# A change to a kernel

A Trainium2 kernel in raw Bass. Each change is traced through the code before it is run; then its result is given, and at the end why.

## The inputs

The reference program's inputs, by name, type and shape:

~~~text
x: float32 [128, 32, 128]
ctx_1024: float32 [128, 257, 128]
mask_BxS2_bf1: bool [128, 257]
L0_xattn_ln1_s: float32 [128]
L0_xattn_ln1_b: float32 [128]
L0_xattn_lnc_s: float32 [128]
L0_xattn_lnc_b: float32 [128]
L0_xattn_Wq: float32 [128, 1024]
L0_xattn_Wkv: float32 [128, 2048]
L0_xattn_null_kv: float32 [2, 64]
L0_xattn_Wo: float32 [1024, 128]
L0_xattn_lno_s: float32 [128]
L0_xattn_lno_b: float32 [128]
L0_attn_Wqkv: float32 [384, 128]
L0_attn_bqkv: float32 [384]
L0_attn_Wout: float32 [128, 128]
L0_attn_bout: float32 [128]
L0_attn_proj: float32 [16, 8, 64]
L0_ffn_w_gate: int32 [384, 128]
L0_ffn_w_up: int32 [384, 128]
L0_ffn_w_down: int32 [128, 384]
L1_xattn_Wq: float32 [128, 128]
L1_xattn_bq: float32 [128]
L1_xattn_Wk: float32 [128, 128]
L1_xattn_bk: float32 [128]
L1_xattn_Wv: float32 [128, 128]
L1_xattn_bv: float32 [128]
L1_xattn_Wo: float32 [128, 128]
L1_xattn_bo: float32 [128]
L1_attn_Wq: float32 [256, 128]
L1_attn_Wkv_down: float32 [64, 128]
L1_attn_Wk_up: float32 [256, 64]
L1_attn_Wv_up: float32 [256, 64]
L1_attn_Wo: float32 [128, 256]
L1_ffn_router_w: float32 [128, 16]
L1_ffn_router_b: float32 [16]
L1_ffn_w_gate: float32 [16, 128, 176]
L1_ffn_w_up: float32 [16, 128, 176]
L1_ffn_w_down: float32 [16, 176, 128]
L1_ffn_sw_gate: float32 [128, 176]
L1_ffn_sw_up: float32 [128, 176]
L1_ffn_sw_down: float32 [176, 128]
L2_xattn_W_kv: float32 [128, 256]
L2_xattn_b_kv: float32 [256]
L2_xattn_W_o: float32 [128, 128]
L2_xattn_b_o: float32 [128]
L2_attn_w_q: float32 [128, 128]
L2_attn_w_k: float32 [128, 32]
L2_attn_w_v: float32 [128, 32]
L2_attn_w_o: float32 [128, 128]
L2_ffn_gate_w: float32 [6, 128]
L2_ffn_gate_b: float32 [6]
L2_ffn_ew1: float32 [6, 128, 128]
L2_ffn_ew2: float32 [6, 128, 128]
L2_ffn_ew3: float32 [6, 128, 128]
L2_ffn_fc1: float32 [128, 128]
L2_ffn_fc2: float32 [128, 128]
L2_ffn_fc3: float32 [128, 128]
L3_xattn_wq: float32 [128, 128]
L3_xattn_bq: float32 [128]
L3_xattn_wk: float32 [128, 128]
L3_xattn_bk: float32 [128]
L3_xattn_wv: float32 [128, 128]
L3_xattn_bv: float32 [128]
L3_attn_Wq: float32 [128, 128]
L3_attn_Wk: float32 [128, 128]
L3_attn_Wv: float32 [128, 128]
L3_attn_Wo: float32 [128, 128]
L3_ffn_centroids: float32 [64, 128]
L3_ffn_expert_biases: float32 [64]
L3_ffn_Ws_up: float32 [128, 64]
L3_ffn_Ws_down: float32 [64, 128]
L3_ffn_W_up: float32 [64, 128, 64]
L3_ffn_W_down: float32 [64, 64, 128]
~~~

## The kernel

This version passes the check below. Parts that the changes do not touch are left out, as marked.

~~~python
from contextlib import ExitStack
import numpy as np
import concourse.bass as bass
from concourse import mybir
F32 = mybir.dt.float32
BF16 = mybir.dt.bfloat16
U8 = mybir.dt.uint8
U32 = mybir.dt.uint32
I32 = mybir.dt.int32
ALU = mybir.AluOpType
ACT = mybir.ActivationFunctionType
X_AXIS = mybir.AxisListType.X
P = 128
BATCH, SEQ, KEYS = 128, 32, 257
TILES = BATCH * SEQ // P
# ... lines 16 to 26 left out
        self.sem = sem
# ... lines 28 to 32 left out
        self.sem, self.base, self.per, self.first, self.last = signal.sem, signal.count, per, first, last
# ... lines 34 to 36 left out
    def at(self, i, n):
        return i * self.per + (self.base + self.first + n)
# ... lines 39 to 48 left out
    def link(self, ins):
        self.n += 1
        ins.then_inc(self.c.sem, 1)
        self.eng.wait_ge(self.c.sem, self.c.before(self.n) if self.i is None else self.c.at(self.i, self.n))
# ... lines 53 to 93 left out
    out, at, parts = {}, 0, []
# ... lines 95 to 100 left out
SCRATCH = 17200
class Core:
    def __init__(self, nc, ctx, dram):
        self.nc, self.ctx, self.dram = nc, ctx, dram
        self.loads = []
        self.stage_no = 0
        self.X_spare = self.sb("x_tokens", [P, TILES + 2, P])
        self.X = self.X_spare[:, 1:TILES + 2, :]
        self.const = self.sb("consts", [P, CONST.shape[1]])
        self.psum = ctx.enter_context(nc.psum_tensor("psum_banks", [P, 8, 512], F32))
        self.bank = [self.psum[:, b, :] for b in range(8)]
        self.stat = self.sb("ln_stat", [P, 6])
        self.meanvar = self.sb("ln_meanvar", [P, 2])
        self.vareps = self.sb("ln_vareps", [P, 1])
        self.rstd = self.sb("ln_rstd", [P, 1])
        self.rstd_first = self.sb("ln_rstd_first", [P, 1])
        self.rstd_second = self.sb("ln_rstd_second", [P, 1])
        self.ln_eps6 = self.sb("ln_eps6", [P, 1])
        self.minus_half = self.sb("minus_half", [P, 32])
        self.ln_eps = self.sb("ln_eps", [P, 1])
        self.xn = self.sb("x_normed", [P, P])
        self.xnT = self.sb("x_normed_T", [P, P])
        self.carrier = self.sb("wait_carrier", [P, 1])
        self.zero4 = self.sb("zero4", [P, 4])
        self.mask_in = self.sb("mask_in", [P, KEYS], U8)
        self.mask_bias = self.sb("mask_bias", [P, KEYS])
        self.out_meanvar = self.sb("out_meanvar", [P, 2])
        self.out_vareps = self.sb("out_vareps", [P, 1])
        self.out_stat = self.sb("out_stat", [P, 6])
        self.out_rstd = self.sb("out_rstd", [P, 1])
        self.top_at = self.sb("route_top_at", [P, 8], U32)
        self.shift_T = self.sb("shift_T", [P, 2, P], BF16)
        self.shift_high = self.sb("shift_high", [P, 16], BF16)
# ... lines 134 to 139 stand in the diff
    def scratch(self, shapes):
        out, at = {}, 0
        for name, shape in shapes.items():
            n = int(np.prod(shape[1:]))
            t = self.area[0:shape[0], at:at + n]
            if len(shape) == 3:
                t = t.rearrange("p (a b) -> p a b", a=shape[1])
            if len(shape) == 4:
# ... lines 148 to 154 stand in the diff
            self.signals[name] = Signal(self.ctx.enter_context(self.nc.semaphore(name)))
        return self.signals[name]
    def plain_sig(self, name):
        s = Signal(self.ctx.enter_context(self.nc.semaphore(name)))
        s.count = 0
        return s
# ... lines 161 to 163 left out
    def load(self, name, shape, src=None, dt=F32):
        t = self.sb("w_" + name, shape, dt)
        self.loads.append((self.stage_no, t, self.dram[name] if src is None else src))
        return t
    def rows(self, name, n):
        t = self.sb("r_" + name, [P, n])
        self.loads.append((self.stage_no, t, self.dram[name].partition_broadcast(P)))
        return t
    def column(self, name):
        t = self.sb("c_" + name, [P, 1])
        self.loads.append((self.stage_no, t, self.dram[name].rearrange("(p a) -> p a", a=1)))
        return t
class Norm:
# ... lines 177 to 188 left out
    def dve_stats(self, dve, chain, i):
        k = self.k
        chain.link(dve.bn_stats(k.stat[:, :], k.X[:, self.tile(i), :]))
        dve.memset(k.carrier[:, :], 0.0)
        dve.bn_aggr(k.meanvar[:, :], k.stat[:, :]).then_inc(self.var.sem, 1)
    def pool(self, pool, i):
        k = self.k
        pool.wait_ge(self.var.sem, self.count(self.var, i))
        pool.tensor_tensor(k.vareps[:, :], k.meanvar[:, 1:2], k.ln_eps[:, :], ALU.add).then_inc(self.pool_step.sem, 1)
# ... lines 198 to 225 left out
class Plan:
    def __init__(self, loop, peel, end, step, first=-1):
        self.loop, self.peel, self.end, self.step, self.first = loop, peel, end, step, first
    def run(self, eng, one):
        for r in range(self.first, self.loop):
            one(Round(self, Tile(self, None, r)))
        with eng.Fori(0, (self.peel - self.loop) // self.step) as i:
            for r in range(self.step):
                one(Round(self, Tile(self, i, self.loop + r)))
        for r in range(self.peel, self.end):
            one(Round(self, Tile(self, None, r)))
class Tile:
    def __init__(self, plan, i, o):
        self.plan, self.i, self.o = plan, i, o
    def __add__(self, n):
        return Tile(self.plan, self.i, self.o + n)
# ... lines 242 to 244 left out
    def index(self, per=1, n=0):
        return self.o * per + n if self.i is None else self.i * (self.plan.step * per) + (self.o * per + n)
    def known(self, below):
        return self.i is not None or self.o < below
class Round:
    def __init__(self, plan, t):
        self.t = t
        r = plan.loop if t.i is not None else t.o
        self.third, self.after, self.coming, self.own, self.turned, self.ended, self.left = (
            0 <= r + d < TILES for d in (3, 2, 1, 0, -1, -2, -3))
class PerTile:
    def __init__(self, signal, per, beyond=0):
        self.sem, self.base, self.per = signal.sem, signal.count, per
        signal.count += per * TILES + beyond
    def at(self, t, n):
        return t.index(self.per, self.base + n)
class PerPair:
    def __init__(self, signal, per, tiles):
        self.sem, self.base, self.per = signal.sem, signal.count, per
        signal.count += per * tiles
    def at(self, t):
        n = self.base + self.per * (t.o // 2 + 1)
        return n if t.i is None else t.i * self.per + n
class Steps:
    def __init__(self, signal, plan, names):
        self.sem, self.plan, self.names = signal.sem, plan, lambda r: names(Round(plan, Tile(plan, None, r)))
        self.first, n = {}, signal.count
        for r in range(plan.first, plan.end):
            self.first[r] = n
            n += len(self.names(r))
        self.per = len(self.names(plan.loop))
        signal.count = n
    def at(self, r, name, done=1):
        if r.i is None:
            return self.first[r.o] + self.names(r.o).index(name) + done
        at = self.first[self.plan.loop] + self.per * (r.o - self.plan.loop) + self.names(self.plan.loop).index(name) + done
        return r.i * (self.plan.step * self.per) + at
class Once:
    def __init__(self, signal, n):
        self.sem, self.base, self.n = signal.sem, signal.count, n
# ... lines 285 to 295 stand in the diff
    def chain_steps(has):
        return ["high", "rest", "middle"] * has.turned + ["stats"] * has.coming + ["sums"] * has.ended
    written, read = (Steps(k.sig(n), plan, misc_steps) for n in ("misc_written", "misc_read"))
    chain = Steps(k.sig("vector_step"), plan, chain_steps)
    loaded = [PerPair(k.sig(f"slot{n}_loaded"), 16, TILES // 2 + 1 - n) for n in range(2)]
    freed = PerTile(k.sig("slot_freed"), 1)
    var, rstd, xn, pool_step = (PerTile(k.sig(n), 1) for n in ("ln_var_ready", "ln_rstd_ready", "xn_ready", "pool_ln_step"))
    k_written, k_read = PerTile(k.sig("k_written"), 4), PerTile(k.sig("k_read"), 4)
    v_written, v_read = PerTile(k.sig("v_written"), 4), PerTile(k.sig("v_read"), 4)
    q_ready = PerTile(k.sig("q_ready"), 2)
    scores_written, max_ready = PerTile(k.sig("scores_written"), 8), PerTile(k.sig("max_ready"), 8)
    turned_written, exp_ready = PerTile(k.sig("probs_T_written"), 8), PerTile(k.sig("exp_ready"), 8)
    last_scores, last_probs = PerTile(k.sig("last_scores"), 1), PerTile(k.sig("last_probs"), 1)
    parts_ready, vl_ready = PerTile(k.sig("shift_parts"), 1), PerTile(k.sig("vl_ready"), 1)
    last_key_kept, pv_done = PerTile(k.sig("last_key_kept"), 1), PerTile(k.sig("pv_done"), 4)
# ... lines 311 to 316 stand in the diff
    wq = k.load(q_w, [P, P]) if has_q else None
    bq = k.column(q_b) if has_q else None
    wk, bk = k.load(k_w, [P, P]), k.column(k_b)
    wv = k.load(v_w, [P, P])
    bv_col, bv_row = k.column(v_b), (k.rows(v_b, P) if relu else None)
    wo = k.load(o_w, [P, P]) if has_o else None
    bo = k.rows(o_b, P) if has_o else None
    ctx, kT, vS, pT, qT, qbd = (a[n] for n in ("ctx", "kT", "vS", "pT", "qT", "qbd"))
# ... lines 325 to 331 left out
    keys_of = ctx.rearrange("p n (b m) -> p n b m", b=NB)
    kT_of = kT.rearrange("p n (b m) -> p n b m", b=NB)
    parts = negm.rearrange("p n (t e b) -> p n t e b", t=4, e=4)
    ctx4 = k.dram["ctx4"]
# ... lines 336 to 343 left out
    def sp(sp):
        for n in range(2):
            sp.dma_start(ctx[:, n, :], ctx4[n]).then_inc(loaded[n].sem, 16)
        def one(r):
            if r.own:
                sp.wait_ge(v_written.sem, v_written.at(r.t, 4))
                sp.sem_inc(freed.sem, 1)
                if r.t.known(TILES - 1):
                    sp.dma_start(ctx[:, r.t.odd, :], ctx4[(r.t + 2).index()]).then_inc(loaded[r.t.odd].sem, 16)
        plan.run(sp, one)
        for n in range(2):
            sp.wait_ge(loaded[n].sem, loaded[n].at(Tile(plan, None, TILES - n)))
    def pool(pool):
        def spread(t, b):
# ... lines 358 to 363 stand in the diff
                pool.wait_ge(var.sem, var.at(t, 1))
                pool.tensor_tensor(k.vareps[:, :], k.meanvar[:, 1:2], k.ln_eps[:, :], ALU.add).then_inc(pool_step.sem, 1)
                pool.wait_ge(pool_step.sem, pool_step.at(t, 1))
# ... lines 367 to 376 left out
            if r.ended:
# ... lines 378 to 385 left out
                    ins = pool.tensor_tensor(halves[:, n], by_lane[:, n, :, 0:2], by_lane[:, n, :, 2:4], ALU.add)
                ins.then_inc(lane_step.sem, 1)
                pool.wait_ge(lane_step.sem, lane_step.at(t, 2))
# ... lines 389 to 394 stand in the diff
                pool.wait_ge(read.sem, read.at(r.t, "q" if has_q else "x"))
                pool.tensor_tensor(last_keys[:, :].rearrange("p (b t) -> p b t", b=NB), bc(keys_of[:, t.odd, :, KEYS - 1], 2, 4),
                                   bc(k.zero4[:, :], 1, NB), ALU.add).then_inc(last_key_kept.sem, 1)
# ... lines 398 to 400 left out
        plan.run(pool, one)
# ... lines 402 to 529 left out
    def act(act):
        rectified = ACT.Relu if relu else ACT.Identity
        def one(r):
            for s in range(8):
# ... lines 534 to 560 left out
                if s % 2 == 0:
# ... lines 562 to 567 left out
                    if there and not relu:
# ... lines 569 to 578 left out
        plan.run(act, one)
    def dve(dve):
        def link(ins, r, name):
            ins.then_inc(chain.sem, 1)
            dve.wait_ge(chain.sem, chain.at(r.t, name))
# ... lines 584 to 596 left out
        def residual(r):
            x = k.X[:, (r.t + -3).index(), :]
# ... lines 599 to 601 left out
                return
            dve.tensor_tensor(tmp[:, :], M[:, 0:P], bo[:, :], ALU.add).then_inc(read.sem, 1)
            dve.wait_ge(read.sem, read.at(r.t, "out"))
            if relu:
# ... lines 606 to 612 stand in the diff
                    t = r.t + -2
                    dve.wait_ge(pv_done.sem, pv_done.at(t, 4))
                    dve.wait_ge(lanes_ready.sem, lanes_ready.at(t, 0))
                    dve.tensor_tensor(heads[:, 1, :], SUM[:, :], lane_mask, ALU.mult).then_inc(sum_read.sem, 1)
# ... lines 617 to 625 left out
                if s == 1 and r.coming:
                    link(dve.bn_stats(k.stat[:, :], k.X[:, (r.t + 1).index(), :]), r, "stats")
# ... lines 628 to 633 left out
                if s == 2 and r.coming:
# ... lines 635 to 637 left out
                    dve.tensor_scalar(k.xn[:, :], k.X[:, (r.t + 1).index(), :], k.meanvar[:, 0:1], k.rstd[:, 0:1],
                                      ALU.subtract, ALU.mult).then_inc(xn.sem, 1)
                if s == 3 and r.own:
                    dve.wait_ge(written.sem, written.at(r.t, "vlast"))
                    dve.wait_ge(vl_ready.sem, vl_ready.at(r.t, 0))
                    if relu:
# ... lines 644 to 647 left out
                if relu and s % 2 == 0:
# ... lines 649 to 656 left out
                if s == 6 and r.ended:
                    t = r.t + -2
                    dve.wait_ge(lanes_ready.sem, lanes_ready.at(t, 1))
# ... lines 660 to 665 stand in the diff
        dve.memset(last_p[:, :], 0.0)
        dve.memset(vl[:, :], 0.0)
        dve.tensor_copy(lane_mask.rearrange("p (b j q) -> p b j q", b=NB, j=4), bc(bc(k.c("lane"), 1, NB), 3, SEQ))
# ... lines 669 to 672 left out
        plan.run(dve, one)
    return {"sync": sp, "pool": pool, "tensor": pe, "scalar": act, "vector": dve}
def cross_buffers(k):
    return k.scratch({"ctx": [P, 2, NB * KEYS], "kT": [P, 2, NB * KEYS], "vS": [P, 2, NB * 256], "pT": [P, 2, 1024],
# ... lines 677 to 700 left out
def self_attention(k, kind, s):
    nt, hd = (2, 32) if kind == "L1" else (4, 8)
    D, E, T, O, SUM, A, MID, OUT = k.bank[0], k.bank[1], k.bank[2], k.bank[3:5], k.bank[4], k.bank[5], k.bank[6], k.bank[7]
    plan = Plan(2, TILES - 4, TILES + 2, 2, -3) if kind == "L2" else Plan(1, TILES - 3, TILES + 1, 2, -3)
    def chain_steps(has):
        if kind == "L1":
            return (["max"] * has.own + ["stats"] * has.third + ["rs", "rr"] * has.own)
        if kind == "L2":
            return (["cos", "sin", "low", "high"] * has.coming + ["stats"] * has.third + ["rr", "w"] * has.turned
                    + ["ms"] * has.after)
        return (["E"] * has.own + ["rr", "w"] * has.turned + ["R", "max"] * has.own + ["stats"] * has.third)
    chain = Steps(k.sig("vector_step"), plan, chain_steps)
    var, rstd, xn, pool_step = (PerTile(k.sig(n), 1) for n in ("ln_var_ready", "ln_rstd_ready", "xn_ready", "pool_ln_step"))
    xT_written, xT_read, qkv_written, qkv_read, mid_written = (
        PerTile(k.sig(n), 1) for n in ("xT_written", "xT_read", "qkv_written", "qkv_read", "mid_written"))
    mid_read = PerTile(k.sig("mid_read"), 1) if kind != "L3" else None
    operands, vm_ready, scores_written, scores_read, probs_ready = (
        PerTile(k.sig(n), 1) for n in ("operands_ready", "vm_ready", "scores_written", "scores_read", "probs_ready"))
    spread = PerTile(k.sig("operands_spread"), 1) if kind != "L1" else None
    turned_written, turned_read, pv_done, heads_read, out_written, out_read = (
        PerTile(k.sig(n), 1) for n in ("probs_T_written", "probs_T_read", "pv_done", "heads_read", "out_written", "out_read"))
# ... lines 722 to 749 left out
    def pool(pool):
        def normal(t):
            pool.wait_ge(var.sem, var.at(t, 1))
            pool.tensor_tensor(k.vareps[:, :], k.meanvar[:, 1:2], k.ln_eps[:, :], ALU.add).then_inc(pool_step.sem, 1)
# ... lines 754 to 1028 left out
        def link(ins, r, name):
            ins.then_inc(chain.sem, 1)
            dve.wait_ge(chain.sem, chain.at(r.t, name))
# ... lines 1032 to 1180 left out
def null_key_attention(k):
# ... lines 1182 to 1215 left out
    plan = Plan(1, TILES - 2, TILES + 1, 1, -2)
# ... lines 1217 to 1229 left out
    written, read = (Steps(k.sig(n), plan, misc_steps) for n in ("misc_written", "misc_read"))
    chain = Steps(k.sig("vector_step"), plan, chain_steps)
# ... lines 1232 to 1240 left out
        PerTile(k.sig(n), 1) for n in ("null_left_ready", "out_var_ready", "out_pool_step", "out_rstd_ready"))
# ... lines 1242 to 1247 left out
    def sp(sp):
        for b in range(NB):
            sp.dma_start(a["slots"][:, b, :], k.dram["ctx_rows"][0, b]).then_inc(loaded[b].sem, 16)
# ... lines 1251 to 1253 left out
        def load(t, b):
            sp.wait_ge(z_ready.sem, z_ready.at(t + -1, b + 1))
            sp.dma_start(a["slots"][:, b, :], k.dram["ctx_rows"][t.index(), b]).then_inc(loaded[b].sem, 16)
        def one(r):
            if r.own:
# ... lines 1259 to 1263 left out
                for t in range(4):
                    sp.dma_start(a["zn"][4 * t:4 * t + 4, :], last_values[r.t.index(), :, t]).then_inc(zn_loaded.sem, 16)
# ... lines 1266 to 1270 left out
        for b in range(NB):
            sp.wait_ge(loaded[b].sem, loaded[b].at(Tile(plan, None, TILES if b < 2 else TILES - 1), 16))
# ... lines 1273 to 1294 left out
            def link(ins, n):
                ins.then_inc(x_pool.sem, 1)
                pool.wait_ge(x_pool.sem, x_pool.at(t, n))
# ... lines 1298 to 1539 left out
        def link(ins, r, name):
            ins.then_inc(chain.sem, 1)
            dve.wait_ge(chain.sem, chain.at(r.t, name))
# ... lines 1543 to 1702 left out
def linear_attention(k):
# ... lines 1704 to 1725 left out
    written, read = Once(k.sig("misc_written"), order), Once(k.sig("misc_read"), order)
    var, pool_step, rstd, xn, biased = (
        Once(k.sig(n), TILES) for n in ("ln_var_ready", "pool_ln_step", "ln_rstd_ready", "xn_ready", "bias_added"))
# ... lines 1729 to 1734 left out
    link_sem = Once(k.sig("vector_step"), 4 + 3 * TILES)
    def pool(pool):
        for t in range(TILES + 1):
            if there(t):
                pool.wait_ge(var.sem, var.at(t + 1))
                pool.tensor_tensor(k.vareps[:, :], k.meanvar[:, 1:2], k.ln_eps[:, :], ALU.add).then_inc(pool_step.sem, 1)
                pool.wait_ge(pool_step.sem, pool_step.at(t + 1))
                pool.tensor_tensor(k.rstd[:, :], k.vareps[:, :], k.minus_half[:, 0:1], ALU.pow).then_inc(rstd.sem, 1)
            if t:
                pool.wait_ge(xn.sem, xn.at(t))
                pool.tensor_tensor(k.X[:, t - 1, :], k.X[:, t - 1, :], bo[:, :], ALU.add).then_inc(biased.sem, 1)
# ... lines 1746 to 1857 left out
    def dve(dve):
        done = 0
        def link(ins):
            nonlocal done
            done += 1
            ins.then_inc(link_sem.sem, 1)
            dve.wait_ge(link_sem.sem, link_sem.at(done))
# ... lines 1865 to 1895 left out
        def add_out(t):
            dve.wait_ge(biased.sem, biased.at(t + 1))
            dve.wait_ge(written.sem, written.at(events["out", t]))
            dve.tensor_tensor(k.X[:, t, :], k.X[:, t, :], M[:, OUT_AT], ALU.add).then_inc(read.sem, 1)
# ... lines 1900 to 1927 left out
        assert done == link_sem.n, (done, link_sem.n)
# ... lines 1929 to 1937 left out
def feed_forward(k, kind, up_w, down_w, fb, router=None, router_b=None):
    norm = Norm(k)
    if kind == "L0":
        groups = [(192, g * 384, g * 192, None) for g in range(2)]
    elif kind == "L1":
        groups = [(176, g * 352, g * 176, g if g < MOE1_EXPERTS else None) for g in range(MOE1_EXPERTS + 1)]
    elif kind == "L2":
        groups = [(128, g * 256, g * 128, g if g < MOE2_EXPERTS else None) for g in range(MOE2_EXPERTS + 1)]
    else:
        groups = [(512, g * 512, g * 512, 8 * g) for g in range(8)] + [(64, 4096, 4096, None)]
# ... lines 1948 to 1952 left out
    G, NQ = len(groups), len(quads)
# ... lines 1954 to 1956 left out
    plan, turned, done = [], 0, 0
# ... lines 1958 to 2087 left out
    def dve(dve):
# ... lines 2089 to 2192 left out
        with dve.Fori(0, TILES) as i:
# ... lines 2194 to 2227 left out
            for g in range(COUNTS_AT + 2, G):
                fw, c0, h0, e = groups[g]
# ... lines 2230 to 2240 left out
def routed_by_slots(k):
    E, W, H, C = MOE1_EXPERTS, 2 * MOE1_WIDTH, MOE1_WIDTH // 2, CAPACITY
    CT, CHUNKS = 8, TILES // 8
    SLOTS = E * C
    a = k.scratch({
        "xn": [P, TILES, P], "xnT": [P, TILES, P], "rows": [P, 4, 3 * P], "xT": [P, 2, 3 * P], "gate": [P, 2, 512],
# ... lines 2247 to 2255 stand in the diff
    both = lambda t: t.rearrange("p (n t) -> p n t", n=2)
    by_expert = lambda t: t.rearrange("p (t e) -> p t e", e=E)
# ... lines 2258 to 2265 stand in the diff
    groups = TILES // 4
    units = [(E, 4 * g, 4) for g in range(groups)]
    for e in range(E):
        units += [(e, 5 * e, 3), (e, 5 * e + 3, 2)]
# ... lines 2270 to 2276 stand in the diff
        Once(k.sig(n), CHUNKS) for n in ("logits_ready", "logits_shifted", "route_exp", "selected", "counts_written", "counts_read",
                                         "pairs_placed"))
    scattered, in_slots = Once(k.plain_sig("rows_scattered"), 16 * 2 * TILES), [Once(k.sig(f"slot{b}_loaded"), 16 * -(-(NU - groups - b) // 4))
                                                                       for b in range(4)]
    rows_used, turned, taken = (Once(k.sig(n), NU - groups) for n in ("rows_turned", "rows_T_written", "rows_T_read"))
    up_done, gate_done, h_done = (Once(k.sig(n), 2 * NU) for n in ("up_written", "gate_ready", "hidden_ready"))
# ... lines 2283 to 2289 stand in the diff
    def tiles_of(c):
        return range(CT * c, CT * c + CT)
    def sp(sp):
        def load(u):
            n, (e, j, m) = u - groups, units[u]
# ... lines 2295 to 2298 left out
        def store(u):
            n, (e, j, m) = u - groups, units[u]
# ... lines 2301 to 2304 left out
        for u in range(groups, groups + 3):
            load(u)
        for u in range(groups, NU):
# ... lines 2308 to 2312 left out
    def pool(pool):
        def root(c):
            pool.wait_ge(var.sem, var.at(c + 1))
            pool.tensor_tensor(a["ve"], a["mv"][:, :, 1], k.ln_eps[:, 0:1].to_broadcast([P, CT]), ALU.add).then_inc(pool_step.sem, 1)
            pool.wait_ge(pool_step.sem, pool_step.at(c + 1))
            pool.tensor_tensor(a["rstd"], a["ve"], k.minus_half[:, 0:CT], ALU.pow).then_inc(rstd.sem, 1)
        def scatter(c):
            pool.wait_ge(placed.sem, placed.at(c + 1))
            for t in tiles_of(c):
                for n in range(2):
                    pool.indirect_dma_start(xs, bass.IndirectOffsetOnAxis(ap=put_no[:, n, t:t + 1], axis=0), a["xn"][:, t, :], None
# ... lines 2324 to 2326 left out
        for c in range(CHUNKS):
            if c + 1 < CHUNKS:
                root(c + 1)
            scatter(c)
        y_read(pool, groups - 1)
        y_read(pool, NU - 1)
# ... lines 2333 to 2342 stand in the diff
            if g >= 2:
                pe.wait_ge(xT_read.sem, xT_read.at(g - 1))
            for j in range(4):
                mm = pe.transpose(XT[g % 2][:, j * P:(j + 1) * P], a["xn"][:, 4 * g + j, :], k.c("ident"))
# ... lines 2347 to 2354 left out
        def count(c):
# ... lines 2356 to 2360 left out
            pe.matmul(LOGITS, k.c("ones"), bc(a["carry"], 1, CT), start=False, stop=True, skip_group_check=True
                      ).then_inc(counted.sem, 1)
        def turn_rows(u):
            n, (e, j, m) = u - groups, units[u]
# ... lines 2365 to 2370 left out
        def ups(u, half):
# ... lines 2372 to 2374 left out
            if not shared(u) and half == 0:
                pe.wait_ge(taken.sem, taken.at(u - groups + 1))
            x = a["xnT"][:, j:j + 4, :].rearrange("p t c -> p (t c)") if shared(u) else a["xT"][:, (u - groups) % 2, 0:m * P]
# ... lines 2378 to 2396 left out
        pe.wait_ge(counts_read.sem, counts_read.at(CHUNKS))
# ... lines 2398 to 2432 left out
    def dve(dve):
        done = 0
        def link(ins):
            nonlocal done
            done += 1
            ins.then_inc(link_sem.sem, 1)
            dve.wait_ge(link_sem.sem, link_sem.at(done))
# ... lines 2440 to 2479 left out
        def place(c):
# ... lines 2481 to 2483 left out
            dve.tensor_tensor(a["carry"], a["carry"], a["sum"], ALU.add)
            dve.tensor_tensor(tmp, oh, bc(LOGITS, 1, 2), ALU.mult).then_inc(counts_read.sem, 1)
            dve.wait_ge(counts_read.sem, counts_read.at(c + 1))
            link(dve.tensor_reduce(pos, tmp, X_AXIS, ALU.add))
            dve.tensor_scalar(inside, pos, float(C), None, ALU.is_lt)
            link(dve.tensor_scalar(read, pos, float(C - 1), None, ALU.min))
            dve.scalar_tensor_tensor(a["slot"], a["code"], -float(C), a["pos"], ALU.mult, ALU.add)
            link(dve.scalar_tensor_tensor(a["read"], a["code"], -float(C), a["read"], ALU.mult, ALU.add))
            link(dve.tensor_tensor(slot, slot, pair_no[:, :, cols], ALU.subtract))
            link(dve.tensor_tensor(slot, slot, inside, ALU.mult))
            link(dve.tensor_tensor(slot, slot, pair_no[:, :, cols], ALU.add))
            dve.tensor_tensor(weights[:, :, cols], w, inside, ALU.mult)
            dve.tensor_scalar(get_no[:, :, cols], read, float(SLOTS), None, ALU.add)
            dve.tensor_scalar(put_no[:, :, cols], slot, float(SLOTS), None, ALU.add).then_inc(placed.sem, 1)
# ... lines 2498 to 2504 left out
        def take_rows(u):
            n, (e, j, m) = u - groups, units[u]
# ... lines 2507 to 2510 left out
        def add_shared(u):
            x = k.X[:, 4 * u:4 * u + 4, :].rearrange("p t d -> p (t d)")
# ... lines 2513 to 2515 left out
        link(dve.memset(a["carry"], 0.0))
        stats(0)
        for c in range(CHUNKS):
            normalised(c)
            if c + 1 < CHUNKS:
# ... lines 2521 to 2524 left out
        for u in range(NU + 1):
            if u < NU:
                hidden(u, 0)
            if u + 1 < NU and not shared(u + 1):
                take_rows(u + 1)
            if u < NU:
# ... lines 2531 to 2543 stand in the diff
def routed_by_features(k, kind, up_w, down_w, router, router_b):
    E = {"L2": MOE2_EXPERTS, "L3": MOE3_EXPERTS}[kind]
    C = {"L2": MOE2_EXPERTS + 1, "L3": MOE3_EXPERTS // 2 + 1}[kind]
# ... lines 2547 to 2549 left out
    CT, CHUNKS, G = 8, TILES // 8, TILES // 4
# ... lines 2551 to 2558 left out
    a = k.scratch({
        "xn": [P, 2 * CT, P], "xnT": [P, 2 * CT, P], "wb": [P, 12, 512], "route": [P, 4, CT * E], "wT": [E, 2, 512], "gate": [P, 3, 512], "h": [P, 3, 512],
        "stat": [P, CT, 6], "mv": [P, CT, 2], "ve": [P, CT], "rstd": [P, CT], "best": [P, CT, TOP], "top": [P, 2 * CT],
        "code": [P, 2 * CT], "w": [P, 2 * CT], "s": [P, CT]})
# ... lines 2563 to 2565 left out
    table = k.dram["route_T"]
    n_route = CT * E
    logits_sb, ex, t1, weights = (a["route"][:, n, :].rearrange("p (t e) -> p t e", t=CT) for n in range(4))
    flat = lambda n: a["route"][:, n, :]
    by_tile = lambda t: t.rearrange("p (n t) -> p n t", n=2)
    top, code, w = (by_tile(a[n]) for n in ("top", "code", "w"))
# ... lines 2572 to 2577 left out
        at = (2 * c + o) * P if gated else c * P
        return up[:, at:at + rows(c)]
    STEPS, MULS = (1 + 17, G * (C - 1)) if gated else (1 + 9, 0)
    link_sem = Once(k.sig("vector_step"), STEPS * CHUNKS + MULS)
    var, pool_step, rstd = (Once(k.sig(n), CHUNKS) for n in ("ln_var_ready", "pool_ln_step", "ln_rstd_ready"))
    xn, xT_written, xT_read = (Once(k.sig(n), G) for n in ("xn_ready", "xT_written", "xT_read"))
    logits, shifted, exp_ready, chosen, turned, taken = (
        Once(k.sig(n), CHUNKS) for n in ("logits_ready", "logits_shifted", "route_exp", "selected", "weights_turned", "weights_taken"))
    stored = [Once(k.sig(f"weights_stored_{c}"), 16) for c in range(CHUNKS)]
    per_load = 16 if gated else 32
    spread = [Once(k.sig(f"weights_spread_{b}"), per_load * len(range(b, G * NQ, 3))) for b in range(3)]
    up_done, gate_done, h_done, down_done = (
        Once(k.sig(n), NU) for n in ("up_written", "gate_ready", "hidden_ready", "down_used"))
# ... lines 2591 to 2611 left out
    def pool(pool):
        for c in range(CHUNKS):
            pool.wait_ge(var.sem, var.at(c + 1))
            pool.tensor_tensor(a["ve"], a["mv"][:, :, 1], k.ln_eps[:, 0:1].to_broadcast([P, CT]), ALU.add).then_inc(pool_step.sem, 1)
# ... lines 2616 to 2708 left out
    def dve(dve):
        done = 0
        def link(ins):
            nonlocal done
            done += 1
            ins.then_inc(link_sem.sem, 1)
            dve.wait_ge(link_sem.sem, link_sem.at(done))
# ... lines 2716 to 2745 left out
        def best_two(c):
# ... lines 2747 to 2768 left out
            dve.tensor_tensor(weights, weights, logits_sb, ALU.add).then_inc(chosen.sem, 1)
        def best_eight(c):
# ... lines 2771 to 2803 left out
            dve.tensor_tensor(weights, t1, bc(a["s"], 2, E), ALU.mult).then_inc(chosen.sem, 1)
# ... lines 2805 to 2856 left out
        assert done == link_sem.n, (kind, done, link_sem.n)
    return {"sync": sp, "pool": pool, "tensor": pe, "scalar": act, "vector": dve}
def by_features(k, kind, up_w, down_w, router=None, router_b=None):
    E = {"L0": 0, "L2": MOE2_EXPERTS, "L3": MOE3_EXPERTS}[kind]
    C = {"L0": 3, "L2": MOE2_EXPERTS + 1, "L3": MOE3_EXPERTS // 2 + 1}[kind]
    gated, routed, TOP = kind != "L3", router is not None, 8
    CT, CHUNKS, G = 8, TILES // 8, TILES // 4
# ... lines 2864 to 2886 left out
    logits_sb, ex, t1, weights = (a["wb"][:, n, 0:n_route].rearrange("p (t e) -> p t e", t=CT) for n in range(4)) if routed else (None,) * 4
    flat = lambda n: a["wb"][:, n, 0:n_route]
    by_tile = lambda t: t.rearrange("p (n t) -> p n t", n=2)
    top, code, w = (by_tile(a[n]) for n in ("top", "code", "w"))
# ... lines 2891 to 2897 left out
        at = {"L0": (o * C + c) * P, "L2": (2 * c + o) * P, "L3": c * P}[kind]
        return up[:, at:at + rows(c)]
    STEPS = {"L0": 1, "L2": 1 + 17, "L3": 1 + 9}[kind]
    FIRST = {"L0": 1, "L2": 0, "L3": 0}[kind]
    MULS = G * (C - 1) if kind == "L2" else 0
    link_sem = Once(k.sig("vector_step"), STEPS * CHUNKS + FIRST + MULS)
# ... lines 2904 to 2912 left out
        Once(k.sig(n), NU) for n in ("up_written", "gate_ready", "hidden_ready", "down_used"))
# ... lines 2914 to 2938 left out
    def pool(pool):
        for c in range(CHUNKS):
            pool.wait_ge(var.sem, var.at(c + 1))
            pool.tensor_tensor(a["ve"], a["mv"][:, :, 1], k.ln_eps[:, 0:1].to_broadcast([P, CT]), ALU.add).then_inc(pool_step.sem, 1)
            pool.wait_ge(pool_step.sem, pool_step.at(c + 1))
            pool.tensor_tensor(a["rstd"], a["ve"], k.minus_half[:, 0:CT], ALU.pow).then_inc(rstd.sem, 1)
    def pe(pe):
# ... lines 2946 to 2986 left out
        if routed:
# ... lines 2988 to 2994 left out
            pe.wait_ge(taken.sem, taken.at(CHUNKS))
# ... lines 2996 to 3042 left out
    def dve(dve):
        done = 0
        def link(ins):
            nonlocal done
            done += 1
            ins.then_inc(link_sem.sem, 1)
            dve.wait_ge(link_sem.sem, link_sem.at(done))
# ... lines 3050 to 3080 left out
        def best_two(c):
# ... lines 3082 to 3098 left out
            dve.tensor_tensor(weights, weights, logits_sb, ALU.add).then_inc(chosen.sem, 1)
        def best_eight(c):
# ... lines 3101 to 3115 left out
            dve.tensor_tensor(weights, t1, bc(a["s"], 2, E), ALU.mult).then_inc(chosen.sem, 1)
# ... lines 3117 to 3146 left out
        else:
            for c in range(CHUNKS):
                normalised(c)
                if c + 1 < CHUNKS:
# ... lines 3151 to 3153 left out
        for u in range(NU):
            g, c = units[u]
            ahead, odd = g // 2 + 1, g % 2
            if not routed and c == 0 and ahead < CHUNKS:
                normalised(ahead, 4 * odd, 4)
            hidden(u)
            if not routed and c == 1 and odd and ahead + 1 < CHUNKS:
# ... lines 3161 to 3164 left out
        assert done == link_sem.n, (kind, done, link_sem.n)
    return {"sync": sp, "pool": pool, "tensor": pe, "scalar": act, "vector": dve}
STAGES = ["L0_xattn", "L0_attn", "L0_ffn", "L1_xattn", "L1_attn", "L1_ffn", "L2_xattn", "L2_attn", "L2_ffn", "L3_xattn", "L3_attn", "L3_ffn"]
def perceiver(nc, dram, out):
    with ExitStack() as ctx:
        k = Core(nc, ctx, dram)
        shared = cross_buffers(k)
        fb = ffn_buffers(k)
        k.rows_cleared = ctx.enter_context(nc.semaphore("rows_cleared"))
        stages = []
        for n, name in enumerate(STAGES):
            k.stage_no = n
            if name == "L1_xattn":
                stages.append(cross_attention(k, "L1_xattn_Wq", "L1_xattn_bq", "L1_xattn_Wk", "L1_xattn_bk",
                                              "L1_xattn_Wv", "L1_xattn_bv", "L1_xattn_Wo", "L1_xattn_bo", True, shared))
# ... lines 3180 to 3189 left out
            if name == "L2_ffn":
                stages.append(routed_by_features(k, "L2", "L2_ffn_up", "L2_ffn_down", "L2_ffn_gate_w", "L2_ffn_gate_b"))
            if name == "L3_ffn":
# ... lines 3193 to 3199 stand in the diff
        weights = [ctx.enter_context(nc.semaphore(f"weights_in_{n}")) for n in range(len(stages))]
        x_in = ctx.enter_context(nc.semaphore("x_in"))
        primed = ctx.enter_context(nc.semaphore("primed"))
        stage_done = ctx.enter_context(nc.semaphore("stage_done"))
        stored = ctx.enter_context(nc.semaphore("stored"))
        counts = [16 * sum(1 for l in k.loads if l[0] == n) for n in range(len(stages))]
        block = ctx.enter_context(nc.Block())
# ... lines 3207 to 3209 left out
        def run(eng, which):
            for n, st in enumerate(stages):
                if counts[n]:
                    eng.wait_ge(weights[n], counts[n])
# ... lines 3214 to 3217 left out
        def _(sp):
            sp.dma_start(k.X[:, 0:TILES, :], dram["x"]).then_inc(x_in, 16)
            sp.dma_start(k.const[:, :], dram["const"]).then_inc(x_in, 16)
            for n, dst, src in k.loads:
                shape = dst.shape
                sp.dma_start(dst[(slice(None),) * len(shape)], src).then_inc(weights[n], 16)
            for n in range(10):
                sp.dma_start(dram["expert_rows"][1024 * n:1024 * (n + 1)].rearrange("(p j) d -> p (j d)", p=P),
                             dram["ctx4"][TILES, :, 0:1024]).then_inc(k.rows_cleared, 16)
            start(sp)
            run(sp, "sync")
            sp.dma_start(out, k.X[:, 0:TILES, :]).then_inc(stored, 16)
            sp.wait_ge(stored, 16)
        @block.gpsimd
        def _(pool):
            pool.memset(k.minus_half[:, :], -0.5)
            pool.memset(k.ln_eps[:, :], 1e-5)
            pool.memset(k.ln_eps6[:, :], 1e-6)
            pool.memset(k.zero4[:, :], 0.0)
            pool.memset(k.X[:, TILES, :], 0.0)
# ... lines 3238 to 3320 left out
def kernel(**inputs):
# ... lines 3322 to 3325 left out
    arrays, dram = {}, {}
    for name, v in lay_out(inputs).items():
        arrays[f"in_{name}"] = v
        dram[name] = nc.dram_tensor(f"in_{name}", v.shape, _mybir.dt.from_np(v.dtype), kind="ExternalInput").ap()
    dram["last_values"] = nc.dram_tensor("last_values", (TILES, NB, 4, 512), F32, kind="Internal").ap()
    dram["route_T"] = nc.dram_tensor("route_T", (64, TILES * P), F32, kind="Internal").ap()
    dram["expert_rows"] = nc.dram_tensor("expert_rows", (18432, P), F32, kind="Internal").ap()
    dram["expert_out"] = nc.dram_tensor("expert_out", (10240, P), F32, kind="Internal").ap()
# ... lines 3334 to 3337 left out
~~~

## The check

Each version is built for the chip and then run in the instruction-level simulator with its race detector on. The run must end, and the outputs must be finite and agree with the reference within bounds. A version can fail by a data race, a semaphore race, a deadlock, NaN or inf, wrong values, a read of memory that it has not written, or a refusal by the build. The simulator fills memory that was never written with NaN and refuses most reads of bytes that still belong to an earlier tile.

## Change 1, to the kernel above

~~~diff
--- before.py
+++ after.py
@@ -134,6 +134,11 @@
         self.shift_middle = self.sb("shift_middle", [P, 16], BF16)
         self.own_batch = self.sb("own_batch", [P, NB], BF16)
         self.area = self.sb("scratch", [P, SCRATCH])
+        self.rows_came = self.area[:, SCRATCH - 4 * P:SCRATCH].rearrange("p (t d) -> p t d", t=2)
+        self.rows_at = self.sb("rows_at", [P, 2, 2], U32)
+        self.pair_weights = self.area[:, SCRATCH - 6 * P:SCRATCH - 6 * P + 2 * TILES]
+        self.row_weights = self.area[:, SCRATCH - 5 * P:SCRATCH - 5 * P + 4].rearrange("p (t n) -> p t n", t=2)
+        self.get_at = self.sb("slots_read", [P, 2 * TILES], U32)
         self.signals = {}
     def sb(self, name, shape, dt=F32):
         return self.ctx.enter_context(self.nc.sbuf_tensor(name, shape, dt))
@@ -148,7 +153,7 @@
                 t = t.rearrange("p (a b c) -> p a b c", a=shape[1], b=shape[2])
             out[name] = t
             at += n
-        assert at <= SCRATCH, at
+        assert at <= (SCRATCH - 6 * P if "ctx" in shapes or "carry" in shapes else SCRATCH), at
         return out
     def sig(self, name):
         if name not in self.signals:
@@ -285,11 +290,11 @@
         signal.count += n
     def at(self, n):
         return self.base + n
-def cross_attention(k, q_w, q_b, k_w, k_b, v_w, v_b, o_w, o_b, relu, a):
+def cross_attention(k, q_w, q_b, k_w, k_b, v_w, v_b, o_w, o_b, relu, a, completes=False):
     has_q, has_o = q_w is not None, o_w is not None
     S, W, KV, PV, SUM, M = (k.psum[:, 0:2, 0:KEYS], k.psum[:, 2:4, 0:2 * P], k.bank[4], k.bank[5], k.bank[6], k.bank[7])
     LAG = 3
-    plan = Plan(3, TILES - 1, TILES + 3, 2)
+    plan = Plan(3, TILES - 3 if completes else TILES - 1, TILES + 3, 2)
     def misc_steps(has):
         return (["out"] * has.left + ["turned"] * has.turned + ["vlast"] * has.own + ["x"] * has.coming
                 + ["q"] * (has.coming and has_q))
@@ -311,6 +316,10 @@
     pv_read, sum_read = PerTile(k.sig("pv_read"), 1), PerTile(k.sig("sum_read"), 1)
     lane_step, lanes_ready = PerTile(k.sig("lane_step"), 2), PerTile(k.sig("lanes_ready"), 1)
     out_normed, heads_ready = PerTile(k.sig("out_normed"), 1), PerTile(k.sig("heads_ready"), 1)
+    if completes:
+        rows_set, rows_came, completed = PerTile(k.sig("rows_set"), 1), PerTile(k.plain_sig("rows_came"), 32), PerTile(
+            k.sig("rows_added"), 2)
+        get_no, pair_weights = (t.rearrange("p (n t) -> p n t", n=2) for t in (k.get_at[:, :], k.pair_weights))
     cleared = k.sig("cleared")
     cleared.count += 1
     all_clear = cleared.count
@@ -358,6 +367,14 @@
             pool.tensor_tensor(qbd[:, t.odd, b * P:(b + 2) * P].rearrange("p (b j q) -> p b j q", b=2, j=4),
                                bc(qT[:, 32 * b:32 * b + 64].rearrange("p (b q) -> p b q", b=2), 2, 4),
                                bc(bc(k.c("lane_scaled"), 1, 2), 3, SEQ), ALU.mult).then_inc(q_ready.sem, 1)
+        def gather(t):
+            u = t + -2
+            pool.wait_ge(rows_set.sem, rows_set.at(u, 1))
+            pool.wait_ge(completed.sem, completed.at(u + -1, 0))
+            for n in range(2):
+                pool.indirect_dma_start(k.rows_came[:, t.odd, n * P:(n + 1) * P], None, k.dram["expert_out"],
+                                        bass.IndirectOffsetOnAxis(ap=k.rows_at[:, t.odd, n:n + 1], axis=0)
+                                        ).then_inc(rows_came.sem, 16)
         def one(r):
             if r.coming:
                 t = r.t + 1
@@ -389,6 +406,8 @@
                 pool.wait_ge(out_normed.sem, out_normed.at(t, 0))
                 pool.tensor_tensor(lanes.rearrange("p n (b q) -> p n b q", b=NB), halves[:, :, :, 0], halves[:, :, :, 1], ALU.add
                                    ).then_inc(lanes_ready.sem, 1)
+            if completes and r.third:
+                gather(r.t + 3)
             if r.coming:
                 t = r.t + 1
                 pool.wait_ge(loaded[t.odd].sem, loaded[t.odd].at(t))
@@ -606,7 +625,20 @@
                 dve.scalar_tensor_tensor(out=x, in0=tmp[:, :], scalar=0.0, in1=x, op0=ALU.max, op1=ALU.add)
             else:
                 dve.tensor_tensor(x, x, tmp[:, :], ALU.add)
+        def set_rows(t):
+            dve.tensor_copy(k.row_weights[:, t.odd, :], pair_weights[:, :, t.index()])
+            dve.tensor_copy(k.rows_at[:, t.odd, :], get_no[:, :, t.index()]).then_inc(rows_set.sem, 1)
+        def add_rows(t):
+            u, x = t + -2, k.X[:, t.index(), :]
+            dve.wait_ge(rows_set.sem, rows_set.at(u, 1))
+            dve.wait_ge(rows_came.sem, rows_came.at(u, 32))
+            for n in range(2):
+                dve.scalar_tensor_tensor(x, k.rows_came[:, t.odd, n * P:(n + 1) * P], k.row_weights[:, t.odd, n:n + 1], x,
+                                         ALU.mult, ALU.add).then_inc(completed.sem, 1)
+                dve.wait_ge(completed.sem, completed.at(u, n + 1))
         def one(r):
+            if completes and r.third:
+                set_rows(r.t + 3)
             for s in range(8):
                 b, h = divmod(s, 2)
                 if s == 4 and r.ended:
@@ -660,6 +692,8 @@
                     link(dve.reciprocal(out_sum[:, 1, :], lanes[:, 1, :]), r, "sums")
                     dve.wait_ge(heads_ready.sem, heads_ready.at(t, 0))
                     dve.tensor_tensor(out_sum[:, 0, :], lanes[:, 0, :], out_sum[:, 1, :], ALU.mult).then_inc(out_normed.sem, 1)
+            if completes and r.after and r.own:
+                add_rows(r.t + 2)
         if relu:
             dve.tensor_scalar(neg_bv[:, :], bv_row[:, :], -1.0, None, ALU.mult)
         dve.memset(negm[:, :, :], 0.0)
@@ -2247,9 +2281,9 @@
         "h": [P, 4, 512], "y": [P, 2, 3 * P], "lg": [P, CT * E], "pr": [P, CT * E], "t": [P, 2 * CT * E], "oh": [P, 2 * CT * E],
         "sel": [P, CT * E], "carry": [P, E], "sum": [P, E], "stat": [P, CT, 6], "mv": [P, CT, 2], "ve": [P, CT], "rstd": [P, CT],
         "nm": [P, CT], "rs": [P, CT], "top": [P, 2 * CT], "code": [P, 2 * CT], "w": [P, 2 * CT], "pos": [P, 2 * CT],
-        "inside": [P, 2 * CT], "slot": [P, 2 * CT], "read": [P, 2 * CT], "weights": [P, 2 * TILES]})
-    put_at, get_at = k.sb("slots_written", [P, 2 * TILES], U32), k.sb("slots_read", [P, 2 * TILES], U32)
-    gathered = k.area[:, 0:2 * TILES * P].rearrange("p (t n d) -> p t n d", t=TILES, n=2)
+        "inside": [P, 2 * CT], "slot": [P, 2 * CT], "read": [P, 2 * CT]})
+    put_at, get_at = k.sb("slots_written", [P, 2 * TILES], U32), k.get_at
+    gathered = k.rows_came.rearrange("p t (n d) -> p t n d", n=2)
     up, down = k.load("L1_ffn_up", [P, (E + 1) * W]), k.load("L1_ffn_down", [H, 2 * (E + 1), P])
     rw, rb = k.load("L1_ffn_router_w", [P, E]), k.rows("L1_ffn_router_b", E)
     xs, ys = k.dram["expert_rows"], k.dram["expert_out"]
@@ -2258,8 +2292,8 @@
     lg, pr, sel = by_expert(a["lg"]), by_expert(a["pr"]), by_expert(a["sel"])
     tmp, oh = (a[n].rearrange("p (n t e) -> p n t e", n=2, e=E) for n in ("t", "oh"))
     top, code, w, pos, inside, slot, read, weights, put_no, get_no = (
-        both(t) for t in (a["top"], a["code"], a["w"], a["pos"], a["inside"], a["slot"], a["read"], a["weights"],
-                          put_at[:, :], get_at[:, :]))
+        both(t) for t in (a["top"], a["code"], a["w"], a["pos"], a["inside"], a["slot"], a["read"],
+                          k.pair_weights, put_at[:, :], get_at[:, :]))
     backwards, pair_no = k.c("expert_backwards"), both(k.c("pair_no"))
     XT, R, U, Y = k.bank[0:2], k.bank[2], k.bank[3:7], (k.bank[7], k.bank[2])
     LOGITS = by_expert(R[:, 0:CT * E])
@@ -2270,7 +2304,7 @@
     NU = len(units)
     shared = lambda u: u < groups
     STEPS = 27
-    link_sem = Once(k.sig("vector_step"), 1 + STEPS * CHUNKS + 3 * groups)
+    link_sem = Once(k.sig("vector_step"), 1 + STEPS * CHUNKS + groups + 2)
     var, pool_step, rstd = (Once(k.sig(n), CHUNKS) for n in ("ln_var_ready", "pool_ln_step", "ln_rstd_ready"))
     xn, xT_written, xT_read = Once(k.sig("xn_ready"), groups), Once(k.sig("xT_written"), groups), Once(k.sig("xT_read"), groups)
     logits, shifted, exp_ready, chosen, counted, counts_read, placed = (
@@ -2283,7 +2317,7 @@
     down_done = Once(k.sig("down_used"), NU)
     y_added, y_copied = Once(k.sig("y_read"), groups), Once(k.sig("y_copied"), NU - groups)
     put_back = [Once(k.sig(f"expert_out_stored_{b}"), 16 * (NU - groups) // 2) for b in range(2)]
-    came = [Once(k.plain_sig(f"gathered_{g}"), 16 * 8) for g in range(groups)]
+    came = Once(k.plain_sig("first_gathered"), 16 * 4)
     def y_read(eng, u):
         c, n = (y_added, u + 1) if shared(u) else (y_copied, u + 1 - groups)
         eng.wait_ge(c.sem, c.at(n))
@@ -2333,10 +2367,10 @@
         pool.wait_ge(scattered.sem, scattered.at(16 * 2 * TILES))
         for b in range(2):
             pool.wait_ge(put_back[b].sem, put_back[b].at(put_back[b].n))
-        for t in range(TILES):
+        for t in range(2):
             for n in range(2):
                 pool.indirect_dma_start(gathered[:, t, n, :], None, ys, bass.IndirectOffsetOnAxis(ap=get_no[:, n, t:t + 1], axis=0)
-                                        ).then_inc(came[t // 4].sem, 16)
+                                        ).then_inc(came.sem, 16)
     def pe(pe):
         def turn_x(g):
             pe.wait_ge(xn.sem, xn.at(g + 1))
@@ -2531,13 +2565,12 @@
                 hidden(u, 1)
             if u and shared(u - 1):
                 add_shared(u - 1)
-        for g in range(groups):
-            dve.wait_ge(came[g].sem, came[g].at(came[g].n))
-            for n in range(2):
-                for t in range(4 * g, 4 * g + 4):
-                    ins = dve.scalar_tensor_tensor(k.X[:, t, :], gathered[:, t, n, :], weights[:, n, t:t + 1], k.X[:, t, :],
-                                                   ALU.mult, ALU.add)
-                link(ins)
+        dve.wait_ge(came.sem, came.at(came.n))
+        for n in range(2):
+            for t in range(2):
+                ins = dve.scalar_tensor_tensor(k.X[:, t, :], gathered[:, t, n, :], weights[:, n, t:t + 1], k.X[:, t, :],
+                                               ALU.mult, ALU.add)
+            link(ins)
         assert done == link_sem.n, done
     return {"sync": sp, "pool": pool, "tensor": pe, "scalar": act, "vector": dve}
 NEG_BIG = -3.0e38
@@ -3193,7 +3226,7 @@
                 stages.append(routed_by_features(k, "L3", "L3_ffn_up", "L3_ffn_down", "L3_ffn_centroids", "L3_ffn_expert_biases"))
             if name == "L2_xattn":
                 stages.append(cross_attention(k, None, None, "L2_xattn_Wk", "L2_xattn_bk",
-                                              "L2_xattn_Wv", "L2_xattn_bv", "L2_xattn_W_o", "L2_xattn_b_o", False, shared))
+                                              "L2_xattn_Wv", "L2_xattn_bv", "L2_xattn_W_o", "L2_xattn_b_o", False, shared, completes=True))
             if name == "L3_xattn":
                 stages.append(cross_attention(k, "L3_xattn_wq", "L3_xattn_bq", "L3_xattn_wk", "L3_xattn_bk",
                                               "L3_xattn_wv", "L3_xattn_bv", None, None, False, shared))
~~~

### Trace

1. Hunks in order.
 - Core: `rows_came`, `pair_weights` and `row_weights` become views of `area`. `rows_at` [P,2,2] U32 is new, and `get_at` moves into Core.
 - `scratch`: the limit is lowered by 768 floats when "ctx" or "carry" is in `shapes`.
 - `cross_attention`: a `completes` flag, peel at TILES-3, and signals `rows_set` (1 per tile), `rows_came` (plain, 32 per tile) and `rows_added` (2 per tile).
 - Pool: `gather(r.t + 3)`. Vector: `set_rows(r.t + 3)` at the round start and `add_rows(r.t + 2)` at its end.
 - `routed_by_slots`: weights are kept in `k.pair_weights`, `gathered` is two slots, `link_sem` is recounted, the last gathers and additions cover tiles 0 and 1 only, and `came` is one semaphore.
 - `perceiver`: `completes=True` for L2_xattn.

2. Views. With SCRATCH 17200, `pair_weights` is 16432..16496, `row_weights` is 16560..16564 and `rows_came` is 16688..17200, so they are disjoint. The `routed_by_slots` scratch with E = 16 (SLOTS 10240 and `5 * e` tiles of 128 slots): 4096 + 4096 + 1536 + 768 + 1024 + 2048 + 768 = 14336; the routing arrays lg, pr, t, oh, sel add 896, carry and sum 32, stat and mv 64, ve, rstd, nm, rs 32, and the seven 16-wide arrays 112, giving 15472. That is below 16432. The `cross_buffers` list is partly left out, so its sum cannot be formed. SBUF grows by about 16 bytes per partition.

3. Semaphores as a resource. Eight `gathered_{g}` become one, and three are added: fewer in total.

4. L1_ffn tail. Do the two new slots overlap live data? The slots lie above 15472, and the waits on `scattered` and both `put_back` remain before the gathers. `came` gets 4 DMAs of 16, and `dve.wait_ge(came.sem, came.at(came.n))` asks for 64, all of them. A total needs no order between its DMAs. The link count: the old term 3*8 = 24 had 2*8 = 16 from the tail, leaving 8 for `add_shared`; the new term is 8 + 2, which matches one `link(ins)` for each n. It closes. The second addition into tile 0 comes after the link of n = 0.

5. Plan. Rounds -1..2 are peeled, then (29 - 3) / 2 = 13 trips of two cover rounds 3..28, and 29..34 are peeled. In the loop every flag is that of r = 3. `third` must hold up to round 28: 28 + 3 = 31 < 32, true. Tiles set and gathered are 2 (round -1) to 31 (round 28). `r.after and r.own` gives additions for tile 2 (round 0) to 31 (round 29). Both are 30 tiles, so no wait lacks its producer here.

6. Is tile r+2 finished before it is read? `bn_stats` in round r reads tile r+1. Tile 2 is added at the end of round 0 and read in round 1; `dve.wait_ge(completed.sem, completed.at(u, n + 1))` comes after each addition, so the same-engine read is guarded. Tiles 0 and 1 were completed in L1_ffn. It closes.

7. Operands. `rows_at` is copied U32 to U32 with row numbers below 18432, which is exact in fp32. `row_weights[:, t.odd, n:n+1]` is a [P,1] scalar. The indirect DMA is issued from GpSimd, where the Trainium skill puts indirect DMAs. Expert rows were stored before pool passed the `put_back` waits. `row_weights` is written before the `rows_at` copy that increments `rows_set`, and `add_rows` waits for that.

8. Slot reuse. gather(t), u = t-2, waits for `completed.at(u + -1, 0)` = base + 2(u-1). The addition of tile t-2 has index u-2 and ends at base + 2(u-2) + 2, the same number, so the landing slot of parity t.odd is free. For u = 0 the threshold is base - 2; the starting count of a `sig` is in left-out lines, so whether that is negative is not judged.

9. Reuse of `rows_at` rests on `rows_came`. set_rows(r+3) overwrites the index slot of tile r+1, whose gather must be finished; the only evidence on the vector queue is the earlier `dve.wait_ge(rows_came.sem, rows_came.at(u, 32))` for tile r+1. So that wait has to mean what it says. Does it?

10. Counting the increments. Each gather issues two DMAs, both `.then_inc(rows_came.sem, 16)`, on one semaphore for both slots. The base is 0. Round 0: `add_rows(2)` has u = 0 and waits for 32.
 - Round -1: vector runs `set_rows(2)`; pool runs gather(2), two DMAs.
 - Round 0: vector runs `set_rows(3)` at the round start, before it reaches `add_rows(2)`. Pool's gather(3) has u = 1 and waits for `rows_set.at(1, 1)`, already met, and `completed.at(0, 0)` = base, which needs no addition at all.
 So gather(3) may be issued before vector has passed its wait for 32, and nothing makes pool wait for gather(2) to land. Four DMAs can be in flight on one semaphore that can reach 64, while vector waits for 32.

11. Does some other line order gather(r+3) behind the wait in a middle round? Round 10: gather(13), u = 11, waits for `completed.at(10, 0)` = base + 20, which is the addition of tile 11 (index 9) finished in round 9. Vector in round 10 waits for `rows_came` >= 10*32 + 32 = 352, for tile 12. Gather(13) raises 352 to 384. Pool's preceding work in the round follows vector's `sum_read` at s == 4 and ends in `lanes_ready`; vector's `add_rows` comes after s == 7. No printed line puts gather(13) after it. The DMAs of tiles 12 and 13 can overlap.

12. Could queue order save it? Both pairs are issued from GpSimd, but issue order is not completion order. The Trainium skill's page "DMA: Bandwidth & Descriptors" says the 16 engines finish independently, each adding its own one, and that two DMAs in flight sharing a semaphore let the later one's early completions fill the earlier one's count; it advises one semaphore per in-flight slot. Here 352 can be met by part of tile 12 plus part of tile 13. The rest of the kernel shown has per-slot semaphores (`loaded[t.odd]`, `in_slots[b]`, `put_back[b]`, `spread[b]`) or waits for a total (`came`, `scattered`). `rows_came` does neither.

13. Consequences: `add_rows` could read `rows_came[:, t.odd, ...]` before its bytes land, and `set_rows` could overwrite indices of an unfinished gather. Both are data races behind the same wait. The wait itself is the first thing that is wrong, in round 0. The last trips behave alike up to `add_rows(30)` in round 28; in round 29 `add_rows(31)` waits for 30*32 = 960, which is the full total.

14. Weighing. The stage tail, the plan, slot reuse, operands and read order of X all close. The open fault is the intermediate wait on `rows_came` with a second slot's DMAs adding to the same semaphore. It arises on the first trip from the structure of the waits, so the race detector is expected to report it as a semaphore race. The forecast is failure by a wait that different increments can meet, with the data race a weaker second naming of the same place.

Verdict before the run: it fails with a semaphore race (chance of passing: 12 in 100).

### Result

The version failed with a semaphore race.

~~~text
SemaphoreRace: DVE (I-23764) waits for semaphore $201 rows_came >= 32, which can be met by Pool (I-1979) (incremented it to 16), Pool (I-1982) (incremented it to 32) and also by Pool (I-2001) (incremented it to 48), Pool (I-2004) (incremented it to 64): on hardware the wait may pass after either.
~~~

## Trying a fix

Step 10 found this fault: `add_rows(2)` waits for `rows_came >= 32`; the message counts one gather's pair to 16 and 32 and the next gather's pair to 48 and 64. Both slots share one semaphore, so each slot needs its own, in the manner of `loaded[t.odd]`.

~~~diff
--- before.py
+++ after.py
@@ -318,6 +318,6 @@
     out_normed, heads_ready = PerTile(k.sig("out_normed"), 1), PerTile(k.sig("heads_ready"), 1)
     if completes:
-        rows_set, rows_came, completed = PerTile(k.sig("rows_set"), 1), PerTile(k.plain_sig("rows_came"), 32), PerTile(
-            k.sig("rows_added"), 2)
+        rows_set, completed = PerTile(k.sig("rows_set"), 1), PerTile(k.sig("rows_added"), 2)
+        rows_came = [PerPair(k.plain_sig(f"rows_came_{n}"), 32, TILES // 2 - 1) for n in range(2)]
         get_no, pair_weights = (t.rearrange("p (n t) -> p n t", n=2) for t in (k.get_at[:, :], k.pair_weights))
     cleared = k.sig("cleared")
@@ -375,5 +375,5 @@
                 pool.indirect_dma_start(k.rows_came[:, t.odd, n * P:(n + 1) * P], None, k.dram["expert_out"],
                                         bass.IndirectOffsetOnAxis(ap=k.rows_at[:, t.odd, n:n + 1], axis=0)
-                                        ).then_inc(rows_came.sem, 16)
+                                        ).then_inc(rows_came[t.odd].sem, 16)
         def one(r):
             if r.coming:
@@ -632,5 +632,5 @@
             u, x = t + -2, k.X[:, t.index(), :]
             dve.wait_ge(rows_set.sem, rows_set.at(u, 1))
-            dve.wait_ge(rows_came.sem, rows_came.at(u, 32))
+            dve.wait_ge(rows_came[t.odd].sem, rows_came[t.odd].at(u))
             for n in range(2):
                 dve.scalar_tensor_tensor(x, k.rows_came[:, t.odd, n * P:(n + 1) * P], k.row_weights[:, t.odd, n:n + 1], x,
~~~

Per slot, `gather(t)` waits for the additions of tile t-2, which follow the vector wait on that same semaphore, so later increments are ordered after it. Indices u = 0..29 give 15 tiles per parity, and `u.o // 2 + 1` counts them from 32 to 480, in the loop as well. One more semaphore is taken, while the change freed more. What remains is a second fault hidden behind the first, such as scratch shared across stages in left-out lines. Chance of passing: 85 in 100.

The patched version passed the check.

The pass confirms that one semaphore per landing slot removes the reported race, and that the left-out code hides no other fault that the check finds; the patched version was not run on a chip. The patch cures the fault and adds no wait: the gathers of two neighbouring tiles may still overlap, so it gives up only one more semaphore. The printed lines show no other place with the same slip. The hunks were not tested singly.

## Why change 1 failed

For DMAs in flight, a wait for less than a semaphore's total holds only if each increment that it does not count is ordered after the wait, or after the increments that it counts. The Trainium skill's DMA page gives the reason: each engine posts its own increments, so of two DMAs in flight on one semaphore the later can fill the earlier's count. A chip could add rows that have not landed. Before the change each `came[t // 4]` was awaited at its full total of 16 * 8, so nothing uncounted remained.

The trace in hindsight. The forecast was right. Steps 10 and 12 decided it, and both hold. Recounted, 15472, 16432, 13 trips, 352, 384, 960 and the link count of 8 + 2 all hold. Step 11's ordering after `sum_read` rests on left-out Pool lines, and step 12's claim about the rest of the kernel partly on left-out waits. Step 13's early read and index overwrite depend on the same wait, and the patched version closes both with it. Step 2's unformed sum for `cross_buffers` and step 8's threshold of base - 2 are settled for the simulator by the pass, since both stand unchanged in the patched version.

To carry over. When a change prefetches into two slots by DMA, take each wait for less than the semaphore's total and check whether the other slot's DMA may already be issued; if so, give each slot its own semaphore, or order that DMA's issue after the wait or after the increments that it counts.
